# A change to a kernel

A Trainium2 kernel in raw Bass. Each change is traced through the code before it is run; then its result is given, and at the end why.

## The inputs

The reference program's inputs, by name, type and shape:

~~~text
x: float32 [3125, 256]
src: int32 [50000]
dst: int32 [50000]
edge_type_64: int32 [50000]
L0_gnn_fc1_w: float32 [256, 256]
L0_gnn_attn_l1: float32 [8, 32]
L0_gnn_attn_r1: float32 [8, 32]
L0_gnn_bias1: float32 [256]
L0_gnn_fc2_w: float32 [256, 256]
L0_gnn_attn_l2: float32 [1, 256]
L0_gnn_attn_r2: float32 [1, 256]
L0_gnn_bias2: float32 [256]
L0_gnn_wb0: float32 [256, 256]
L0_gnn_bb0: float32 [256]
L0_gnn_wb1: float32 [256, 512]
L0_gnn_bb1: float32 [256]
L1_gnn_query_emb: float32 [256]
L1_gnn_Wq: float32 [256, 256]
L1_gnn_bq: float32 [256]
L1_gnn_Wk: float32 [256, 256]
L1_gnn_bk: float32 [256]
L1_gnn_Wv: float32 [256, 256]
L1_gnn_bv: float32 [256]
L1_gnn_rel_w: float32 [64, 64]
L1_gnn_Wo: float32 [256, 256]
L1_gnn_bo: float32 [256]
L1_gnn_gamma: float32 [256]
L1_gnn_beta: float32 [256]
~~~

## The kernel

This version passes the check below. Parts that the changes do not touch are left out, as marked.

~~~python
import numpy as np
import concourse.bass as bass
from concourse import mybir
from contextlib import ExitStack
F32 = mybir.dt.float32
I32 = mybir.dt.int32
I16 = mybir.dt.int16
BF16 = mybir.dt.bfloat16
U8 = mybir.dt.uint8
ALU = mybir.AluOpType
ACT = mybir.ActivationFunctionType
AX = mybir.AxisListType
P = 128
N, E, D, R = 3125, 50000, 256, 64
BLOCKS = -(-N // P)
# ... lines 16 to 18 left out
GROUP = 8
SLOTS = 4
STEP = GROUP * SLOTS
ITEMS = -(-(TILES + BLOCKS - 1) // STEP) * STEP
GROUPS = ITEMS // GROUP
TURNS = ITEMS // STEP
ICH = -(-ITEMS // P)
LAST = ITEMS - (ICH - 1) * P
H1, H2, H3 = 8, 1, 4
UB = 5
PIECE = 23
# ... lines 30 to 35 stand in the diff
CREDIT = GROUP // QUAD + 1
SUM_BANKS = 4
PAIR = 2 * GROUP + 4
WIDE = D + H1
CHUNK = STEP
CHUNKS = TURNS
LANES = CHUNK // 2
SPAN = 2 * P
TICKS = CHUNKS - 1
# ... lines 45 to 53 left out
class Count:
    def __init__(self, sem):
        self.sem, self.n, self.turn, self.per, self.at = sem, 0, None, 0, 0
    def enter(self, turn, per):
        self.turn, self.per, self.at = turn, per, self.n
    def leave(self, turns):
        assert self.n - self.at == self.per, (self.n - self.at, self.per)
        self.n = self.at + self.per * turns
        self.turn = None
    def add(self, k=1):
        self.n += k
    def value(self):
        return self.n if self.turn is None else self.turn * self.per + self.n
def graph_layers(nc, a, out):
    ctx = ExitStack()
    with ctx:
        def sb(name, shape, dt=F32):
            return ctx.enter_context(nc.sbuf_tensor(name, shape, dt))
        def sem(name):
            return ctx.enter_context(nc.semaphore(name))
# ... lines 74 to 94 left out
        block_i = sb("block_i", [P, ITEMS], I32)
        sum_codes = sb("sum_codes", [1, GROUPS // 2 * PAIR], I32)
# ... lines 97 to 110 left out
        query = query_space[:, 0:BLOCKS * D].rearrange("p (b d) -> p b d", b=BLOCKS)
        scores = sb("scores", [P, ITEMS * H1])
        def by_item(heads):
            return scores[:, 0:ITEMS * heads].rearrange("p (h i) -> p i h", h=heads)
        rows = row_space[:, 0:SLOTS * GROUP * D].rearrange("p (s g d) -> p s g d", s=SLOTS, g=GROUP)
        bias_split = rows[0:1, 0].rearrange("p g d -> p (g d)").bitcast(BF16)[:, 0:3 * 3 * D].rearrange(
            "p (k d) -> p k d", k=3)
        more_rows = query_space.rearrange("p (s g d) -> p s g d", s=SLOTS, g=GROUP)
        row_slots = [rows[:, s] for s in range(SLOTS)] + [more_rows[:, s] for s in range(SLOTS)]
# ... lines 120 to 127 left out
        rel_sb = sb("rel_sb", [R, R])
        rel_mid = sb("rel_mid", [R, R], BF16)
        rel_stack = sb("rel_stack", [P, 2, R], BF16)
# ... lines 131 to 137 left out
        def views(*sizes):
            got, at = [], 0
            for n in sizes:
                got.append(arena[:, at:at + n])
                at += n
            assert at <= ARENA
            return got
        ps = ctx.enter_context(nc.psum_tensor("ps", [P, 8, 512], F32))
# ... lines 146 to 177 left out
        query_onehot = v[1].rearrange("p (s e) -> p s e", s=2)
        type_onehot = v[2].bitcast(BF16).rearrange("p (s e) -> p s e", s=2)
# ... lines 180 to 221 left out
        next_tile, next_column = rows[:, 0, 0, 0:P], rows[:, 0, 0, P:2 * P]
# ... lines 223 to 234 left out
        dve_step, act_step, pool_step = sem("dve_step"), sem("act_step"), sem("pool_step")
# ... lines 236 to 248 left out
        gathered = [sem(f"rows_gathered{s}") for s in range(2 * SLOTS)]
        slot_claimed = sem("rows_slot_claimed")
        parts_made = sem("attention_term_parts_made")
        rel_in = sem("relation_part_moved")
        stats_made = sem("row_statistics_made")
        slot_used = [sem(f"rows_used{s}") for s in range(2 * SLOTS)]
        bcast_in = [sem(f"item_rows_broadcast{s}") for s in range(2)]
        onehot_made = [sem(f"onehot_made{s}") for s in range(2)]
        score_mm = [sem(f"score_products_made{s}") for s in range(2)]
        score_read = [sem(f"score_products_read{s}") for s in range(2)]
        pair_mm = sem("pair_products_made")
        pair_read = sem("pair_products_read")
        seg_in = sem("segment_rows_loaded")
        seg_t = sem("score_transposes_made")
        seg_copied = sem("score_transposes_copied")
        seg_small = sem("chunk_rows_made")
        seg_dve = sem("chunk_rows_used")
        seg_exp = sem("numerators_made")
        seg_back = sem("numerators_transposed")
        weighted_made = sem("weighted_rows_made")
        logits_made, logits_t, ends_made, ends_t, stitched, carried, numer_made, shares_in, factor_in, factor_made = (
            sem("chunk_" + k) for k in ("logits_made", "logits_transposed", "lane_ends_made", "lane_ends_in_rows",
# ... lines 271 to 277 left out
        STAGES = ["items", "node1", "score1", "sum1", "node2", "score2", "soft2", "sum2",
# ... lines 279 to 284 left out
        def pipeline(fori, steps, chain=None, per_block=0):
# ... lines 286 to 298 left out
            with fori(0, BTURNS - 1) as t:
                if chain:
                    chain.enter(t, UB * per_block)
                for j in range(UB):
                    iteration(t + 1, j, False)
                if chain:
                    chain.leave(BTURNS - 1)
# ... lines 306 to 313 left out
        def block_of(buf, t, j):
            return buf[:, bass.ds(t * UB + j, 1)]
        def uses(n, s):
            return sum((GROUPS - 1 - s) // ring + 1 for ring in RINGS[0:n] if s < ring)
        x_t_d = a["x_t"].rearrange("(k p) n -> p k n", k=2)
        def halves(w):
            return w.rearrange("(k p) n -> p k n", k=2)
# ... lines 321 to 326 stand in the diff
        @block.sync
        def _(sp):
            def end():
                sp.sem_inc(phase["sp"], 1)
            sp.wait_ge(consts, 1)
            full, tail = E // P, E % P
            for k, name in enumerate(["src", "dst", "edge_type_64"]):
# ... lines 334 to 350 left out
            unsorted = sp.value_load(order_flag[0:1, 0:1], min_val=0, max_val=1)
            with sp.If(unsorted != 0):
# ... lines 353 to 359 left out
                with nc.sync.Fori(0, full // 2) as t:
                    for k in range(2):
                        sp.wait_ge(sort_row_used[k], t + 1)
                        row = a["dst"][bass.ds(t * (2 * P) + k * P, P)]
# ... lines 364 to 376 left out
            sp.dma_start(bias_all[:, 1, :], a["bb0"].broadcast_to([P, D])).then_inc(weights_in[0], 16)
# ... lines 378 to 385 left out
            def load_xt(stage_no):
                def go(t, j):
                    if not early(t, j, UB):
                        sp.wait_ge(node_mm, nth_block(t, j, stage_no, 1 - UB))
                    sp.dma_start(x_t[:, j], x_t_d[:, :, bass.ds((t * UB + j) * P, P)]).then_inc(x_loaded[j], 16)
                return go
            def load_x(t, j):
                if not early(t, j, UB):
                    sp.wait_ge(x_used, nth_block(t, j, 0, 1 - UB))
                sp.dma_start(x_n[:, j], a["x"][bass.ds((t * UB + j) * P, P), :]).then_inc(x_loaded[j], 16)
            def load_v(t, j):
                if not early(t, j, UB):
                    sp.wait_ge(x_used, nth_block(t, j, 1, 1 - UB))
                sp.dma_start(stage[:, j, 1], tab_v[bass.ds((t * UB + j) * P, P), :]).then_inc(x_loaded[j], 16)
            def store(stage_no, *tables):
                def go(t, j):
                    sp.wait_ge(node_act, nth_block(t, j, stage_no, 1))
                    for k, table in enumerate(tables):
                        sp.dma_start(table[bass.ds((t * UB + j) * P, P), :], stage[:, j, k]).then_inc(node_stored[j], 16)
# ... lines 405 to 409 left out
            for k, name in enumerate(["attn_l1", "attn_r1"]):
                sp.dma_start(attn[:, k, :], a[name].broadcast_to([P, D])).then_inc(weights_in[0], 16)
            def store_wide(t, j):
                sp.wait_ge(node_act, nth_block(t, j, 0, 1))
                sp.dma_start(tab_feat1[bass.ds((t * UB + j) * P, P), :],
                             wide_stage[:, j, 0:WIDE]).then_inc(node_stored[j], 16)
            pipeline(nc.sync.Fori, [(0, load_xt(0)), (4, store_wide)])
            stored(BTURNS)
            end()
            def score_rows(layer, name, first):
                begin(sp, name, ["dve", "pe", "act"])
                if layer == 2:
                    sp.wait_ge(parts_made, layer + 1)
                    sp.dma_start(rel_stack[R:P, 0, :], rel_mid[:]).then_inc(rel_in, 16)
                flat = [rows_d[x].rearrange("i e -> (i e)") for x in (first, "block_dst")]
                with nc.sync.Fori(0, TURNS) as u:
                    for s in range(SLOTS):
                        sp.wait_ge(onehot_made[s % 2], nth(u, s) + (layer * HALF + 1))
                        for k in range(2):
                            row = flat[k][bass.ds(u * (STEP * P // 2) + s * GROUP * P // 2, GROUP * P // 2)]
# ... lines 430 to 439 left out
            with nc.allow_non_contiguous_dma(reason="first and last keys of the lanes"):
# ... lines 441 to 448 left out
            with nc.sync.Fori(0, TURNS) as u:
                for s in range(SLOTS):
                    sp.wait_ge(onehot_made[s % 2], nth(u, s) + 1)
                    row = flat_dst[bass.ds(u * (STEP * P // 2) + s * GROUP * P // 2, GROUP * P // 2)]
# ... lines 453 to 458 left out
            sp.dma_start(bias_all[:, 1, :], a["bb1"].broadcast_to([P, D])).then_inc(weights_in[1], 16)
# ... lines 460 to 462 left out
            for k, name in enumerate(["attn_l2", "attn_r2"]):
                sp.dma_start(attn[:, k, :], a[name].broadcast_to([P, D])).then_inc(weights_in[1], 16)
            pipeline(nc.sync.Fori, [(0, load_xt(1)), (4, store(1, tab_feat2))])
# ... lines 466 to 474 left out
            sp.dma_start(bias_all[:, 0, :], a["bias2"].broadcast_to([P, D])).then_inc(weights_in[2], 16)
            sp.dma_start(query_col[:], a["query"]).then_inc(weights_in[2], 16)
# ... lines 477 to 482 left out
            pipeline(nc.sync.Fori, [(0, load_x), (4, store(2, tab_k, tab_v))])
# ... lines 484 to 486 left out
            seg_rows("soft3", H3, P // H3)
# ... lines 488 to 490 left out
            for k, name in enumerate(["gamma", "beta"]):
                sp.dma_start(bias_all[:, k, :], a[name].broadcast_to([P, D])).then_inc(weights_in[3], 16)
# ... lines 493 to 497 left out
            def store_out(t, j):
# ... lines 499 to 501 left out
                sp.dma_start(out[bass.ds((t * UB + j) * P, m), :], stage[0:m, j, 0]).then_inc(node_stored[j], 16)
            pipeline(nc.sync.Fori, [(0, load_v), (5, store_out)])
            stored(5 * BTURNS)
        @block.gpsimd
        def _(pool):
            step = Count(pool_step)
            def did(ins):
                ins.then_inc(pool_step, 1)
                step.add()
                pool.wait_ge(pool_step, step.value())
# ... lines 512 to 514 left out
            pool.sem_inc(consts, 1)
            for credit in slot_used + onehot_made + score_read + sort_row_used:
                pool.sem_inc(credit, 1)
            pool.sem_inc(sum_mm, CREDIT)
# ... lines 519 to 521 left out
            did(nc.gpsimd.memset(rows[:, 0, 0, 0:2 * P], 0.0))
# ... lines 523 to 540 left out
            did(nc.gpsimd.tensor_scalar(minus_type_no[:], part_no[:], float(R), float(R), ALU.is_ge, ALU.mult))
            did(nc.gpsimd.tensor_tensor(minus_type_no[:], minus_type_no[:], part_no[:], ALU.subtract))
            pool.sem_inc(consts, 1)
            pool.wait_ge(order_known, 1)
            unsorted = pool.value_load(order_flag[0:1, 0:1], min_val=0, max_val=1)
            with pool.If(unsorted != 0):
# ... lines 547 to 549 left out
                with nc.gpsimd.Fori(0, TILES) as t:
                    pool.wait_ge(sort_scattered, t * 16)
                    nc.gpsimd.tensor_copy(sort_record[:, 0:4], sort_cols[:, :, bass.ds(t, 1)]).then_inc(sort_copied, 1)
                    pool.wait_ge(sort_copied, t + 2)
                    pool.sem_inc(sort_ready, 1)
# ... lines 555 to 558 left out
                pool.sem_inc(sort_done, 1)
            def gathers(n, table, name):
                ring, turns, rest = RINGS[n], (GROUPS - 1) // RINGS[n], (GROUPS - 1) % RINGS[n] + 1
                pool.wait_ge(phase["sp"], STAGES.index(name) + 1)
                def indices(u, s):
                    for k in (s, s + 1):
                        pool.wait_ge(gathered[k], u * (16 * GROUP) + (uses(n, k) * 16 * GROUP))
                    nc.gpsimd.tensor_copy(
                        index_slot[:, s:s + 2].rearrange("p s g -> p (s g)"),
                        src_i[:, bass.ds(u * (ring * GROUP) + s * GROUP, 2 * GROUP)]).then_inc(pool_step, 1)
                def gather(u, s, ends):
                    if s % 2 == 0:
                        pool.wait_ge(pool_step, u * (ring // 2) + (s // 2 + 1 + step.n))
# ... lines 572 to 575 left out
                    pool.wait_ge(slot_used[s], u + (uses(n, s) + 1))
                    pool.sem_inc(slot_claimed, 1)
                    for g in range(GROUP):
# ... lines 579 to 581 left out
                        ).then_inc(gathered[s], 16)
                indices(0, 0)
                with nc.gpsimd.Fori(0, turns) as u:
# ... lines 585 to 588 left out
                step.add(GROUPS // 2)
# ... lines 590 to 594 left out
        def _(pe):
            def end():
                pe.sem_inc(phase["pe"], 1)
# ... lines 598 to 636 left out
                pe.wait_ge(x_loaded[j], (t + 1) * 16)
                products_free(t, j, 0)
                for k in range(2):
                    nc.tensor.matmul(ps[:, product_bank(j), :], x_t[:, j, k, :], w_a[:, k, 0:2 * D],
                                     start=k == 0, stop=k == 1)
                terms(x_t, j).then_inc(node_mm, 1)
            pipeline(nc.tensor.Fori, [(0, node1_products)])
# ... lines 644 to 652 stand in the diff
                return banks, [pe.snap(r, min_val=0, max_val=3 * BLOCKS) for r in regs[2 * GROUP:PAIR]]
            def gat_scores(layer, name, heads):
                begin(pe, name, ["dve", "act", "sp"])
                w = BLOCKS * heads
                er_blocks = er_parts[:, 0:3 * w].rearrange("p (b x) -> p b x", b=BLOCKS)
                pe.wait_ge(parts_made, layer + 1)
                with nc.tensor.Fori(0, TURNS) as u:
                    for s in range(SLOTS):
                        if s % 2 == 0:
                            pair = blocks(u, s)
                        bs = pair[s % 2 * GROUP:][0:GROUP]
                        pe.wait_ge(onehot_made[s % 2], nth(u, s) + (layer * HALF + 2))
                        pe.wait_ge(score_read[s % 2], nth(u, s) + (layer * HALF + 1))
                        for g in range(GROUP):
                            bank, at = s % 2 * 4 + g // 2, g % 2 * D
                            e = slice(g * P, (g + 1) * P)
                            for k in range(3):
                                nc.tensor.matmul(ps[:, bank, at:at + w], onehot_t[:, s % 2, 0, e],
                                                 el_parts[:, k, 0:w], start=k == 0, stop=k == 2)
                            last = nc.tensor.matmul(ps[:, bank, at + w:at + w + 3 * heads], onehot_t[:, s % 2, 1, e],
                                                    er_blocks[:, bass.ds(bs[g], 1), :].rearrange("p a x -> p (a x)"),
                                                    start=True, stop=True)
                        last.then_inc(score_mm[s % 2], 1)
                for s in range(2):
                    pe.wait_ge(score_mm[s], (layer + 1) * HALF)
                end()
# ... lines 679 to 706 stand in the diff
                begin(pe, name, ["dve", "act"])
                each = ITEMS // chunks
                m = heads * chunks
                for j in range(each):
                    last = nc.tensor.transpose(ps[0:m, j // 4, j % 4 * P:(j % 4 + 1) * P],
                                               scores[:, j:ITEMS * heads:each], ident[:])
# ... lines 713 to 730 left out
            def sums(n, name, heads, width):
                begin(pe, name, ["dve", "act"])
                with nc.tensor.Fori(0, TURNS) as u:
                    for s in range(SLOTS):
                        if s % 2 == 0:
                            banks, cleared = sum_banks(u, s)
                        bs = banks[s % 2 * GROUP:][0:GROUP]
                        pe.wait_ge(weighted_made, u * SLOTS + (s + 1 + n * GROUPS))
                        for g in range(GROUP):
                            if g % 4 == 0:
                                pe.wait_ge(bank_free, cleared[s % 2 * 2 + g // 4] & 127)
                            last = nc.tensor.matmul(
                                ps[:, SUM_BANKS:2 * SUM_BANKS][:, bass.ds(bs[g], 1), 0:width].rearrange("p a d -> p (a d)"),
# ... lines 744 to 749 left out
            def transposes(before):
                def go(t, j):
                    pe.wait_ge(h_made, nth_block(t, j, before, 1))
# ... lines 753 to 756 left out
            def er_pass(name):
# ... lines 758 to 760 left out
                with nc.tensor.Fori(0, TURNS) as u:
                    for s in range(SLOTS):
                        if s % 2 == 0:
                            pair = blocks(u, s)
                        bs = pair[s % 2 * GROUP:][0:GROUP]
                        pe.wait_ge(onehot_made[s % 2], nth(u, s) + 2)
                        pe.wait_ge(score_read[s % 2], nth(u, s) + 1)
                        for g in range(GROUP):
                            last = nc.tensor.matmul(ps[:, s % 2, g * 3 * H1:(g + 1) * 3 * H1],
                                                    onehot_t[:, s % 2, 1, g * P:(g + 1) * P],
                                                    er_blocks[:, bass.ds(bs[g], 1), :].rearrange("p a x -> p (a x)"),
# ... lines 772 to 776 left out
                for s in range(2):
                    pe.wait_ge(score_mm[s], HALF)
                end()
            def chunk_sums(name):
# ... lines 781 to 806 left out
                def group_sums(c, s, banks, cleared):
                    pe.wait_ge(weighted_made, c * SLOTS + (s + 1))
                    for g in range(GROUP):
                        if g % 4 == 0:
                            pe.wait_ge(bank_free, cleared[s % 2 * 2 + g // 4] & 127)
                        last = nc.tensor.matmul(
                            ps[:, SUM_BANKS:2 * SUM_BANKS][:, bass.ds(banks[s % 2 * GROUP + g], 1), 0:AW].rearrange("p a d -> p (a d)"),
# ... lines 814 to 817 left out
                def period(c, first, last):
                    banks, cleared = sum_banks(c, 0)
                    if not first:
# ... lines 821 to 840 left out
                with nc.tensor.Fori(0, CHUNKS - 2) as u:
# ... lines 842 to 850 left out
            def node2_products(t, j):
                bank = product_bank(j)
# ... lines 853 to 855 left out
                for k in range(2):
                    nc.tensor.matmul(ps[:, bank, :], h_t[:, j, k, :], w_a[:, k, 0:2 * D], start=k == 0, stop=False)
                for k in range(2):
                    nc.tensor.matmul(ps[:, bank, D:2 * D], x_t[:, j, k, :], w_b[:, k, :], start=False, stop=k == 1)
                terms(h_t, j).then_inc(node_mm, 1)
            pipeline(nc.tensor.Fori, [(0, transposes(0)), (1, node2_products)])
# ... lines 862 to 886 left out
            def final_products(t, j):
                at = ps[:, product_bank(j), 0:D]
# ... lines 889 to 892 left out
                nc.tensor.matmul(at, ones_parts[:], bias_parts[:, 0:D], start=False, stop=True).then_inc(node_mm, 1)
            pipeline(nc.tensor.Fori, [(0, transposes(2)), (1, final_products)])
        @block.scalar
        def _(act):
            step = Count(act_step)
            def did(ins):
                ins.then_inc(act_step, 1)
                step.add()
                act.wait_ge(act_step, step.value())
            def end():
                act.sem_inc(phase["act"], 1)
# ... lines 904 to 907 left out
            def copy_transposes(before, bias=None, func=ACT.Identity, keep=False):
                def go(t, j):
                    act.wait_ge(t_made, nth_block(t, j, before, 1))
                    if keep:
                        nc.scalar.copy(block_of(base, t, j), h_n[:, j:j + 1])
                    if not early(t, j, UB):
                        act.wait_ge(node_mm, nth_block(t, j, before + 1, 1 - UB))
# ... lines 915 to 953 left out
            def sums(n, name, heads, width):
# ... lines 955 to 962 left out
                for bank in range(SUM_BANKS):
                    clear(bank).then_inc(bank_free, 1)
                for b in range(BLOCKS):
                    last_quad = act.value_load((quads_i if n else ticked_i)[0:1, b:b + 1], min_val=0,
                                               max_val=QUADS + TICKS)
# ... lines 968 to 974 left out
            def deviation(before, at):
                def go(t, j):
                    act.wait_ge(variance[at], nth_block(t, j, before, 1))
                    nc.scalar.activation(small[:, j, 16 * at + 8:16 * at + 9], small[:, j, 16 * at + 7:16 * at + 8],
                                         ACT.Sqrt, bias=eps_col[:]).then_inc(deviated[at], 1)
# ... lines 980 to 1008 left out
            def pair_onehots(u, s, first=False):
                z = s % 2
                act.wait_ge(bcast_in[z], nth(u, s) * 32 + (32 + broadcasts(2)))
                if not first:
                    act.wait_ge(pair_mm, u * (2 * SLOTS) + 2 * (s - 1))
# ... lines 1014 to 1018 left out
                nc.scalar.activation(query_onehot[:, z], query_onehot[:, z], ACT.Relu, scale=-1.0,
                                     bias=ones[:, 0:1]).then_inc(onehot_made[z], 1)
# ... lines 1021 to 1027 left out
            act.wait_ge(onehot_made[1], 3 * HALF + 1)
# ... lines 1029 to 1034 left out
        def _(dve):
            step = Count(dve_step)
            vec = nc.vector
            def did(ins):
                ins.then_inc(dve_step, 1)
                step.add()
                dve.wait_ge(dve_step, step.value())
            def then(ins):
                ins.then_inc(dve_step, 1)
                step.add()
            def all_but(k):
                dve.wait_ge(dve_step, step.value() - k)
            def end():
                dve.sem_inc(phase["dve"], 1)
            def signal(sem):
                dve.sem_inc(sem, 1)
            def sort_edges():
                inner = Count(sort_step)
                def then(ins):
                    ins.then_inc(sort_step, 1)
                    inner.add()
                    dve.wait_ge(sort_step, inner.value())
# ... lines 1057 to 1108 left out
            unsorted = dve.value_load(order_flag[0:1, 0:1], min_val=0, max_val=1)
# ... lines 1110 to 1117 left out
            signal(lo_known)
# ... lines 1119 to 1125 left out
            signal(edge_dve)
# ... lines 1127 to 1139 left out
            signal(edge_dve)
# ... lines 1141 to 1148 left out
            did(vec.tensor_copy(block_i[:], item_f[:, 1, :]))
            did(vec.tensor_scalar(sum_pairs[:, :, 0:2 * GROUP],
                                  block_i[0:1].rearrange("p (k i) -> p k i", i=2 * GROUP),
# ... lines 1152 to 1165 left out
            signal(edge_dve)
# ... lines 1167 to 1177 left out
            for m, c in ((P, slice(0, ICH - 1)), (LAST, slice(ICH - 1, ICH))):
# ... lines 1179 to 1185 left out
            signal(edge_dve)
            end()
            def attention_columns(k, count, heads):
                dve.wait_ge(weights_in[k], 16 * count)
                for side in range(2):
                    did(vec.tensor_tensor(tmp_n[:, 0:2, :], w_a[:, :, 0:D],
                                          attn[:, side:side + 1, :].broadcast_to([P, 2, D]), ALU.mult))
                    did(vec.tensor_reduce(w_el[:, :, side, 0:heads],
                                          tmp_n[:, 0:2, :].rearrange("p k (h d) -> p k h d", h=heads), AX.X, ALU.add))
                signal(edge_dve)
            begin(dve, "node1", ["pe", "act", "sp"])
            attention_columns(0, 5, H1)
            def residual(stage_no):
                def go(t, j):
                    dve.wait_ge(node_act, nth_block(t, j, stage_no, 1))
                    vec.tensor_tensor(block_of(base, t, j), ps[:, product_bank(j), D:2 * D].unsqueeze(1),
                                      bias_all[:, 1:2, :], ALU.add).then_inc(node_dve, 1)
                return go
            pipeline(vec.Fori, [(0, residual(0))])
# ... lines 1205 to 1212 left out
            def onehots(layer, u, s):
                z = s % 2
                dve.wait_ge(bcast_in[z], nth(u, s) * 32 + (32 + broadcasts(layer)))
                vec.tensor_scalar(onehot_t[:, z], bcast[:, z], part_no[:], None,
                                  ALU.is_equal).then_inc(onehot_made[z], 1)
            def gat_scores(layer, name, heads, own_onehots):
# ... lines 1219 to 1224 left out
                signal(parts_made)
                if own_onehots:
                    onehots(layer, 0, 0)
                    onehots(layer, 0, 1)
# ... lines 1229 to 1231 left out
                def hot(u, s):
                    then(vec.tensor_tensor(
                        hi_onehot[:, s % 2, :, 0:BLOCKS],
                        iota_free[:, 0:BLOCKS].unsqueeze(1).broadcast_to([P, GROUP, BLOCKS]),
                        src_hi[:, bass.ds(u * STEP + s * GROUP, GROUP)].unsqueeze(2).broadcast_to([P, GROUP, BLOCKS]),
                        ALU.is_equal))
                def turn(u, ends):
                    for s in range(SLOTS):
                        z = s % 2
                        dve.wait_ge(score_mm[z], nth(u, s) + (layer * HALF + 1))
                        all_but(0)
                        got = ps[:, z * 4:z * 4 + 4, :].rearrange("p q (i x) -> p (q i) x", i=2)[:, :, 0:PICKS * heads]
                        picked = product[:, z, :, 0:PICKS * heads].rearrange("p i (h b) -> p i h b", h=heads)
                        then(vec.tensor_tensor(picked, got.rearrange("p i (b h) -> p i h b", h=heads),
                                               hi_onehot[:, z, :, 0:PICKS].unsqueeze(2).broadcast_to(
                                                   [P, GROUP, heads, PICKS]), ALU.mult))
                        if ends and s == SLOTS - 1:
                            all_but(0)
                        else:
                            hot(u + (s + 1) // SLOTS, (s + 1) % SLOTS)
                            all_but(1)
                        signal(score_read[z])
                        vec.tensor_reduce(by_item(heads)[:, bass.ds(u * STEP + s * GROUP, GROUP), :], picked,
                                          AX.X, ALU.add)
                        if own_onehots and not (ends and s + 2 >= SLOTS):
                            onehots(layer, u + (s + 2) // SLOTS, (s + 2) % SLOTS)
                hot(0, 0)
                all_but(0)
                with vec.Fori(0, TURNS - 1) as u:
                    step.enter(u, SLOTS * 2)
                    turn(u, False)
                    step.leave(TURNS - 1)
                turn(TURNS - 1, True)
                did(vec.memset(chunk_col[:, 0:1], 0.0))
                e = scores[:, 0:ITEMS * heads]
                did(vec.scalar_tensor_tensor(e, e, 0.2, e, ALU.mult, ALU.max))
                end()
            def pair_scores(layer, name):
# ... lines 1270 to 1314 stand in the diff
                begin(dve, name, ["pe", "act"])
                each, m = ITEMS // chunks, heads * chunks
                L = each * P
                dst, score, gap, top = (b[0:m] for b in seg)
                dve.wait_ge(seg_in, 16 * (rows_before + heads))
                did(vec.memset(gap[:, 0:1], -BIG))
                did(vec.memset(gap[:, L:L + 1], -BIG))
# ... lines 1322 to 1329 left out
                signal(seg_dve)
                dve.wait_ge(seg_small, 2 * n + 1)
                did(vec.tensor_copy(chunk_row[:, 0:4, 0:m], ps[0:1, 0, :].rearrange("p (k c) -> p k c", k=4)[:, :, 0:m]))
                head_top, tail_top, head_dst, tail_dst, whole, joint, a0, b0, before, after, a1, b1 = (
# ... lines 1334 to 1345 left out
                did(vec.tensor_tensor_scan(before, a0, b0, -BIG, ALU.add, ALU.max))
                did(vec.tensor_tensor_scan(after[:, ::-1], a1[:, ::-1], b1[:, ::-1], -BIG, ALU.add, ALU.max))
                signal(seg_dve)
# ... lines 1349 to 1356 left out
                signal(seg_dve)
# ... lines 1358 to 1360 left out
            def sums(n, name, heads, width, nth_pass):
                begin(dve, name, ["pe", "act"])
                ring, turns, rest = RINGS[nth_pass], GROUPS // RINGS[nth_pass], GROUPS % RINGS[nth_pass]
# ... lines 1364 to 1366 left out
                shares = by_item(heads) if heads == H1 else in_psum.rearrange("p (h i) -> p i h", h=heads)
                def build(u, s):
                    z = s % 2
                    first = u * (ring * GROUP) + s * GROUP
                    share = shares[:, bass.ds(first, GROUP), :]
                    dve.wait_ge(sum_mm, u * (ring * GROUP // QUAD) + ((s - 1) * GROUP // QUAD + n * QUADS + TICKS + CREDIT))
                    vec.tensor_tensor(
                        onehot[:, z], ps[:, SHARE_BANK:SHARE_BANK + 1, IOTA_AT:IOTA_AT + P].broadcast_to([P, GROUP, P]),
                        block_dst[:, bass.ds(first, GROUP)].unsqueeze(2).broadcast_to([P, GROUP, P]),
                        ALU.is_equal)
                    dve.wait_ge(gathered[s], u * (16 * GROUP) + ((uses(nth_pass, s) + 1) * 16 * GROUP))
                    vec.tensor_tensor(weighted[:, z, :, 0:D].rearrange("p i (h d) -> p i h d", h=heads),
                                      row_slots[s].rearrange("p i (h d) -> p i h d", h=heads),
                                      share.unsqueeze(3).broadcast_to([P, GROUP, heads, D // heads]),
                                      ALU.mult).then_inc(slot_used[s], 1)
                    vec.tensor_copy(weighted[:, z, :, D:D + heads], share).then_inc(weighted_made, 1)
                with vec.Fori(0, turns) as u:
# ... lines 1384 to 1387 left out
                dve.wait_ge(weighted_made, (n + 1) * GROUPS)
# ... lines 1389 to 1394 left out
            def mean_rows(t, j, heads):
                did(vec.tensor_tensor(h_n[:, j].rearrange("p (h d) -> p h d", h=heads),
                                      block_of(acc, t, j)[:, 0, 0:D].rearrange("p (h d) -> p h d", h=heads),
                                      block_of(inv_sum, t, j)[:, 0, 0:heads].unsqueeze(2).broadcast_to(
                                          [P, heads, D // heads]), ALU.mult))
            def slot_free(t, j, before):
                if not early(t, j, UB):
                    dve.wait_ge(t_made, nth_block(t, j, before, 1 - UB))
            def er_pass(name):
# ... lines 1404 to 1406 left out
                signal(parts_made)
                def dst_onehots(u, s):
                    z = s % 2
                    dve.wait_ge(bcast_in[z], nth(u, s) * 16 + 16)
                    vec.tensor_scalar(onehot_t[:, z, 1], bcast[:, z, 1], part_no[:], None,
                                      ALU.is_equal).then_inc(onehot_made[z], 1)
                def read(u, s):
                    z = s % 2
                    dve.wait_ge(score_mm[z], nth(u, s) + 1)
                    vec.tensor_reduce(by_item(H1)[:, bass.ds(u * STEP + s * GROUP, GROUP), :],
# ... lines 1417 to 1424 left out
                with vec.Fori(0, TURNS - 2) as u:
# ... lines 1426 to 1428 left out
                for s in range(SLOTS):
                    read(TURNS - 1, s)
                    if s < 2:
                        dst_onehots(TURNS - 1, s + 2)
                for z in range(2):
                    dve.wait_ge(score_read[z], HALF + 1)
# ... lines 1435 to 1438 left out
            def lane_tables():
# ... lines 1440 to 1473 left out
                signal(cross_known)
            def chunk_sums(name):
# ... lines 1476 to 1484 left out
                def make_logits(c, turn, half):
# ... lines 1486 to 1488 left out
                    for s in range(SLOTS):
                        dve.wait_ge(gathered[half * SLOTS + s], turn * (16 * GROUP) + 16 * GROUP)
# ... lines 1491 to 1551 left out
                def rescale(c):
# ... lines 1553 to 1555 left out
                    bank = dve.value_load(sum_codes[0:1, bass.ds(c * (2 * PAIR) + (2 * GROUP - 1 - PAIR), 1)], min_val=0,
                                          max_val=SUM_BANKS - 1)
# ... lines 1558 to 1566 left out
                def build(c, half, g):
# ... lines 1568 to 1577 left out
                    vec.tensor_tensor(weighted[:, z, :, 0:D].rearrange("p i (h d) -> p i h d", h=H1),
                                      wide_rows[:, half * SLOTS + g, :, 0:D].rearrange("p i (h d) -> p i h d", h=H1),
                                      share.unsqueeze(3).broadcast_to([P, GROUP, H1, D // H1]),
                                      ALU.mult).then_inc(slot_used[half * SLOTS + g], 1)
# ... lines 1582 to 1612 left out
                dve.wait_ge(weighted_made, GROUPS)
# ... lines 1614 to 1809 left out
~~~

## The check

Each version is built for the chip and then run in the instruction-level simulator with its race detector on. The run must end, and the outputs must be finite and agree with the reference within bounds. A version can fail by a data race, a semaphore race, a deadlock, NaN or inf, wrong values, a read of memory that it has not written, or a refusal by the build. The simulator fills memory that was never written with NaN and refuses most reads of bytes that still belong to an earlier tile.

## Change 1, to the kernel above

~~~diff
--- before.py
+++ after.py
@@ -30,6 +30,9 @@
 ROW = 16
 RINGS = [2 * SLOTS, 2 * SLOTS, SLOTS, 2 * SLOTS]
 BTURNS = BLOCKS // UB
+TRIO = 12
+TRIOS = GROUPS // TRIO
+HALVES = 3
 PICKS = BLOCKS + 3
 QUAD = 4
 QUADS = ITEMS // QUAD
@@ -321,6 +324,8 @@
         def nth(u, s):
             return u * (SLOTS // 2) + s // 2
         HALF = GROUPS // 2
+        def relation_of(h):
+            return ps[:, 2 * HALVES + h % 2, h // 2 % 2 * (2 * P):h // 2 % 2 * (2 * P) + GROUP // 2 * R]
         TR_BANK, W_BANK, ROW_BANK = 0, 1, 2
         def broadcasts(layer):
             return 16 * HALF + 32 * HALF * (layer - 1) if layer else 0
@@ -644,9 +649,11 @@
             pe.wait_ge(node_mm, BLOCKS)
             end()
             regs = [pe.alloc_register(f"pe_block{g}") for g in range(PAIR)]
+            def item_blocks(first):
+                pe.load(regs[0:2 * GROUP], block_i[0:1, bass.ds(first, 2 * GROUP)])
+                return [pe.snap(r, min_val=0, max_val=BLOCKS - 1) for r in regs[0:2 * GROUP]]
             def blocks(u, s):
-                pe.load(regs[0:2 * GROUP], block_i[0:1, bass.ds(u * STEP + s * GROUP, 2 * GROUP)])
-                return [pe.snap(r, min_val=0, max_val=BLOCKS - 1) for r in regs[0:2 * GROUP]]
+                return item_blocks(u * STEP + s * GROUP)
             def sum_banks(u, s):
                 pe.load(regs, sum_codes[0:1, bass.ds(u * (SLOTS // 2 * PAIR) + s // 2 * PAIR, PAIR)])
                 banks = [pe.snap(r, min_val=0, max_val=SUM_BANKS - 1) for r in regs[0:2 * GROUP]]
@@ -679,28 +686,33 @@
             def pair_scores(layer, name):
                 begin(pe, name, ["dve", "act", "sp"])
                 pe.wait_ge(rel_in, 16)
-                with nc.tensor.Fori(0, TURNS) as u:
-                    for s in range(SLOTS):
+                def group(u, s, bs):
+                    pe.wait_ge(onehot_made[s % 2], u * (TRIO // 2) + (s // 2 + layer * HALF + 2))
+                    for half in range(2):
+                        h = 2 * s + half
+                        pe.wait_ge(pair_read, u * (2 * TRIO) + (h + 1))
+                        items = [(i, half * (GROUP // 2) + i) for i in range(GROUP // 2)]
+                        for i, g in items:
+                            e = slice(g * P, (g + 1) * P)
+                            relation = relation_of(h)[:, i * R:(i + 1) * R]
+                            nc.tensor.matmul(relation, type_onehot[:, s % 2, e], rel_stack[:, 0, :],
+                                             start=True, stop=False)
+                            nc.tensor.matmul(relation, type_onehot[0:R, s % 2, e], rel_stack[0:R, 1, :],
+                                             start=False, stop=True)
+                        for i, g in items:
+                            bank, at = h % HALVES * 2 + i // 2, i % 2 * D
+                            last = nc.tensor.matmul(ps[:, bank, at:at + D], query_onehot[:, s % 2, g * P:(g + 1) * P],
+                                                    query[:, bass.ds(bs[g], 1), :].rearrange("p a d -> p (a d)"),
+                                                    start=True, stop=True)
+                        last.then_inc(pair_mm, 1)
+                def groups_of(u, k):
+                    for s in range(k):
                         if s % 2 == 0:
-                            pair = blocks(u, s)
-                        bs = pair[s % 2 * GROUP:][0:GROUP]
-                        pe.wait_ge(onehot_made[s % 2], nth(u, s) + (layer * HALF + 2))
-                        for half in range(2):
-                            pe.wait_ge(pair_read, u * (2 * SLOTS) + (2 * s + half + 1))
-                            items = [(i, half * (GROUP // 2) + i) for i in range(GROUP // 2)]
-                            for i, g in items:
-                                e = slice(g * P, (g + 1) * P)
-                                relation = ps[:, 4 + half, i * R:(i + 1) * R]
-                                nc.tensor.matmul(relation, type_onehot[:, s % 2, e], rel_stack[:, 0, :],
-                                                 start=True, stop=False)
-                                nc.tensor.matmul(relation, type_onehot[0:R, s % 2, e], rel_stack[0:R, 1, :],
-                                                 start=False, stop=True)
-                            for i, g in items:
-                                bank, at = 2 * half + i // 2, i % 2 * D
-                                last = nc.tensor.matmul(ps[:, bank, at:at + D], query_onehot[:, s % 2, g * P:(g + 1) * P],
-                                                        query[:, bass.ds(bs[g], 1), :].rearrange("p a d -> p (a d)"),
-                                                        start=True, stop=True)
-                            last.then_inc(pair_mm, 1)
+                            pair = item_blocks(u * (TRIO * GROUP) + s * GROUP)
+                        group(u, s, pair[s % 2 * GROUP:][0:GROUP])
+                with nc.tensor.Fori(0, TRIOS) as u:
+                    groups_of(u, TRIO)
+                groups_of(TRIOS, GROUPS - TRIOS * TRIO)
                 pe.wait_ge(pair_mm, 2 * GROUPS)
                 end()
             def soft(n, name, heads, chunks):
@@ -1270,45 +1282,50 @@
                 begin(dve, name, ["pe", "act"])
                 split([rel_stack[0:R, 0, :], rel_mid[:], rel_stack[0:R, 1, :]], rel_sb[:], rel_sb[:])
                 signal(parts_made)
-                dve.sem_inc(pair_read, 2)
+                dve.sem_inc(pair_read, HALVES)
                 def reduce_scores(u, s):
-                    vec.tensor_reduce(by_item(H3)[:, bass.ds(u * STEP + s * GROUP, GROUP), :],
+                    vec.tensor_reduce(by_item(H3)[:, bass.ds(u * (TRIO * GROUP) + s * GROUP, GROUP), :],
                                       pair_product[:, s % 2].rearrange("p i (h d) -> p i h d", h=H3), AX.X, ALU.add)
                 def multiply(u, s, reduce_before):
-                    z = s % 2
-                    dve.wait_ge(gathered[s], u * (16 * GROUP) + ((uses(2, s) + 1) * 16 * GROUP))
+                    z, slot = s % 2, s % SLOTS
+                    dve.wait_ge(gathered[slot], u * (TRIO // SLOTS * 16 * GROUP) + (
+                        (s // SLOTS + uses(2, slot) + 1) * 16 * GROUP))
                     for half in range(2):
+                        h = 2 * s + half
                         items = slice(half * (GROUP // 2), (half + 1) * (GROUP // 2))
-                        dve.wait_ge(pair_mm, u * (2 * SLOTS) + (2 * s + half + 1))
+                        dve.wait_ge(pair_mm, u * (2 * TRIO) + (h + 1))
                         then(vec.tensor_tensor(
                             pair_product[:, z, items, :].rearrange("p i (h d) -> p i h d", h=H3),
-                            rows[:, s, items, :].rearrange("p i (h d) -> p i h d", h=H3),
-                            ps[:, 4 + half, 0:GROUP // 2 * R].rearrange("p (i d) -> p i d", d=R).unsqueeze(2).broadcast_to(
+                            rows[:, slot, items, :].rearrange("p i (h d) -> p i h d", h=H3),
+                            relation_of(h).rearrange("p (i d) -> p i d", d=R).unsqueeze(2).broadcast_to(
                                 [P, GROUP // 2, H3, R]), ALU.add))
                         all_but(0)
                         if half:
-                            signal(slot_used[s])
+                            signal(slot_used[slot])
+                        q_banks = ps[:, h % HALVES * 2:h % HALVES * 2 + 2, :]
                         vec.tensor_tensor(pair_product[:, z, items, :], pair_product[:, z, items, :],
-                                          ps[:, 2 * half:2 * half + 2, :].rearrange("p q (i d) -> p (q i) d", i=2),
+                                          q_banks.rearrange("p q (i d) -> p (q i) d", i=2),
                                           ALU.mult).then_inc(pair_read, 1)
                         if half == 0 and reduce_before:
                             reduce_scores(*reduce_before)
                     return u, s
-                def turn(u, first):
-                    before = None if first else (u - 1, SLOTS - 1)
-                    for s in range(SLOTS):
+                def groups_of(u, k, first):
+                    before = None if first else (u - 1, TRIO - 1)
+                    for s in range(k):
                         if before:
-                            dve.wait_ge(pair_read, u * (2 * SLOTS) + (2 * s + 2))
+                            dve.wait_ge(pair_read, u * (2 * TRIO) + (2 * s + HALVES))
                         before = multiply(u, s, before)
-                step.enter(0, 2 * SLOTS)
-                turn(0, True)
+                    return before
+                step.enter(0, 2 * TRIO)
+                groups_of(0, TRIO, True)
                 step.leave(1)
-                with vec.Fori(0, TURNS - 1) as u:
-                    step.enter(u, 2 * SLOTS)
-                    turn(u + 1, False)
-                    step.leave(TURNS - 1)
-                dve.wait_ge(pair_read, 2 * GROUPS + 2)
-                reduce_scores(TURNS - 1, SLOTS - 1)
+                with vec.Fori(0, TRIOS - 1) as u:
+                    step.enter(u, 2 * TRIO)
+                    groups_of(u + 1, TRIO, False)
+                    step.leave(TRIOS - 1)
+                last = groups_of(TRIOS, GROUPS - TRIOS * TRIO, False)
+                dve.wait_ge(pair_read, 2 * GROUPS + HALVES)
+                reduce_scores(*last)
                 did(vec.memset(chunk_col[:, 0:1], 0.0))
                 end()
             def soft(n, name, heads, chunks, rows_before):
~~~

### Trace

1. The diff, hunk by hunk.
   - Constants TRIO = 12, TRIOS = GROUPS // 12 and HALVES = 3.
   - `relation_of(h)`: PSUM bank 6 + h%2, columns from (h//2%2)*256, width 256.
   - PE `item_blocks(first)`: the body of `blocks`, loading `block_i` at a given first item.
   - PE `pair_scores`: twelve groups per trip plus a tail. Query products go to banks h%3*2 and the next, relations to `relation_of(h)`. Touches onehot_made, pair_read and pair_mm.
   - DVE `pair_scores`: pair_read credit 2 becomes 3. `rows` slot is s % SLOTS. gathered, pair_mm and slot_used indices, the step counts and the last reduce change.

2. Sizes. BLOCKS = 25. 50000 edges make 391 tiles, and 391 + 24 = 415 rounds up to ITEMS = 416. So GROUPS = 52, TURNS = 13, HALF = 26. TRIOS = 4 and the tail is 52 - 48 = 4 groups. Does the cover fit? 4*12 + 4 = 52 groups, 104 halves. The last `item_blocks` start is 4*96 + 2*8 = 400, reading 16 items to 416. The last reduce, (4, 3), writes 408 to 415. Both are in bounds.

3. PE one-hot wait: `u * (TRIO // 2) + (s // 2 + layer * HALF + 2)`. Group 0 gives layer*26 + 2. Group 13 (u=1, s=1) gives 6 + 0 + 2, and the old form at u=3, s=1 gave 6 + 0 + 2. Group 51 (u=4, s=3) gives 24 + 1 + 2, against 12*2 + 1 + 2. Parity of the global group equals s % 2 because 12 is even. ACT's printed `act.wait_ge(pair_mm, u * (2 * SLOTS) + 2 * (s - 1))` counts two pair_mm per group, and the new PE loop still gives two. This agrees.

4. Gather wait: `u * (TRIO // SLOTS * 16 * GROUP) + ((s // SLOTS + uses(2, slot) + 1) * 16 * GROUP)`. One use adds 128. Group 12 (u=1, s=0): 3*128 + (uses+1)*128, the fourth use of slot 0, as group 12 = 3*4 requires. Group 23 (u=1, s=11, slot 3): 384 + (2+uses+1)*128, the sixth use. Group 51: 12*128 + (uses+1)*128, the thirteenth. `signal(slot_used[slot])` follows `all_but(0)` after the second half's relation add, which is the last read of that row slot. The ring is released correctly.

5. Step accounting: each group calls `then` twice, so twelve groups give 24 = 2*TRIO. First trip: enter(0, 24), leave(1). The loop runs four minus one trips, with leave(TRIOS - 1) multiplying by 3. Before the tail the count is base + 96. Tail: u = 4 is an integer, turn is None, and eight more increments arrive to 104. The assertion in `leave` holds and `all_but(0)` waits for exactly the preceding add.

6. Does the wait for the product buffer agree with the new credit? Before group s the completed halves are 2s in the trip, so pair_read is 3 + u*24 + 2s. The wait is `u * (2 * TRIO) + (2 * s + HALVES)`, the same value. For s=1, u=0 it is 5. At the end it is 104 + 3 = 107. Reduce operations therefore start after both multiplies of their group have completed, and the same wait plus queued reduce precedes reuse of a `pair_product` parity two groups later. The deferred reduce stays in its old position.

7. Query banks. h%3*2 gives 0-1, 2-3, 4-5. A trip has 24 halves, and 24%3 = 0, so the rotation continues across trips. PE at half h waits `pair_read >= h + 1`; with 3 credits that means halves 0 to h-3 are complete. Half h overwrites banks last read by half h-3. Examples: h=3 waits for 4, given by the multiply of half 0; first half of trip 1, h=24, waits for 25, given by half 21. Bank by bank, the query side is ordered.

8. Relation columns. 24%4 = 0, so h mod 4 also continues. Locations: h=0 bank 6 columns 0-255; h=1 bank 7 columns 0-255; h=2 bank 6 columns 256-511; h=3 bank 7 columns 256-511; h=4 bank 6 columns 0-255 again. Half 4 may write once halves 0 and 1 are complete, so bytes are never overwritten early. The first matmul's start clears only written bits, and each item's pair of matmuls is adjacent, so the finished sums keep their data.

9. Are the banks, rather than the bytes, also separated? PE at half 2 waits for pair_read >= 3, met at once by `dve.sem_inc(pair_read, HALVES)`. It then writes bank 6 columns 256-511, up to partition 127. DVE's first relation add waits only for pair_mm >= 1, after half 0, and reads bank 6 columns 0-255 on the same partitions. After half 0 signals, PE produces half 1 and enters half 2 as soon as one-hot group 1 is ready. No wait holds half 2 until the read of half 0 completes.

10. Middle case: DVE's multiply of half 9 brings pair_read to 3 + 10 = 13. PE at h=12 waits for 13 and starts relations in bank 6. DVE's next PSUM access is the add of half 10, whose pair_mm >= 11 can be long satisfied, and `relation_of(10)` is bank 6 + 0. Thus the same increment releases a PE write and lets DVE proceed to a read in one bank. The tail has the same shape: h=6 against h=4. Before the change, two credits and banks 4 + half made PE wait until the preceding user of the bank had completed.

11. Can another wait close it? The one-hot wait comes from ACT, whose printed condition is pair_mm, not pair_read. The DVE buffer wait concerns its own past multiplies. Neither orders PE half h after DVE's add of half h-2. The Trainium skill's PSUM page says TensorE writing and VectorE reading one bank and quadrant together is a collision even at disjoint columns, and that guarding must be by bank and quadrant. Disjoint 256-column halves give no protection.

12. Remaining operands: DVE add has one SBUF and one PSUM input; the query multiply likewise. Relation float32 width 256 stays in one bank. Banks 6 and 7 are entered after PE's begin on dve, act and sp; some stage bodies are left out, but nothing printed keeps data there.

13. Counts, slots and bounds close. The open fault is the relation bank shared by halves h and h-2 under a credit of three, in the first trip and later. The forecast is an unordered PE write and DVE read of one PSUM bank; finite correct values would be expected if the checker compared only bytes, which is the remaining uncertainty.

Verdict before the run: it fails with a data race (chance of passing: 17 in 100).

### Result

The version failed with a data race.

~~~text
PsumBankConflict: PSUM bank conflict (core 0): DVE READ(ps) and the earlier PE WRITE(ps) both use PSUM bank 6, partitions 0-31, and nothing orders them: the earlier instruction is PE instruction #3612 and engine DVE is only synchronized with PE instructions through #3597.
Prior Instruction I-5544 :  PE Matmult out=[dt.float32@ps_set+3392:[[4096, 128], [1, 64]]] in=[dt.bfloat16@rel_stack_set:[[128, 128], [1, 64]], dt.bfloat16@arena_set+9344:[[22600, 128], [1, 128]]] start_tensor_calc=True stop_tensor_calc=False tile_size=(128, 128) tile_position=(0, 0) 
Current Instruction I-12930 : DVE TensorTensor wait:S[pair_products_made]>=1 out=[dt.float32@arena_set+5120:[[11300, 128], [1, 1024]]] in=[dt.float32@row_space_set:[[16896, 128], [1, 1024]], dt.float32@ps_set+3072:[[4096, 128], [64, 4], [0, 4], [1, 64]]] op=AluOpType.add  update:S[dve_step]++1
~~~

## Trying a fix

Step 9 found this: PE #3612, bank 6 offset 3392 (half 2, second item), against DVE's half 0 add at 3072, waiting only pair_products_made >= 1. Relation writes need half h - 2 read, pair_read >= h + 2; placing query products first keeps their three-half lead.

~~~diff
--- before.py
+++ after.py
@@ -694,15 +694,16 @@
                         items = [(i, half * (GROUP // 2) + i) for i in range(GROUP // 2)]
                         for i, g in items:
+                            bank, at = h % HALVES * 2 + i // 2, i % 2 * D
+                            nc.tensor.matmul(ps[:, bank, at:at + D], query_onehot[:, s % 2, g * P:(g + 1) * P],
+                                             query[:, bass.ds(bs[g], 1), :].rearrange("p a d -> p (a d)"),
+                                             start=True, stop=True)
+                        pe.wait_ge(pair_read, u * (2 * TRIO) + (h + 2))
+                        for i, g in items:
                             e = slice(g * P, (g + 1) * P)
                             relation = relation_of(h)[:, i * R:(i + 1) * R]
                             nc.tensor.matmul(relation, type_onehot[:, s % 2, e], rel_stack[:, 0, :],
                                              start=True, stop=False)
-                            nc.tensor.matmul(relation, type_onehot[0:R, s % 2, e], rel_stack[0:R, 1, :],
-                                             start=False, stop=True)
-                        for i, g in items:
-                            bank, at = h % HALVES * 2 + i // 2, i % 2 * D
-                            last = nc.tensor.matmul(ps[:, bank, at:at + D], query_onehot[:, s % 2, g * P:(g + 1) * P],
-                                                    query[:, bass.ds(bs[g], 1), :].rearrange("p a d -> p (a d)"),
-                                                    start=True, stop=True)
+                            last = nc.tensor.matmul(relation, type_onehot[0:R, s % 2, e], rel_stack[0:R, 1, :],
+                                                    start=False, stop=True)
                         last.then_inc(pair_mm, 1)
                 def groups_of(u, k):
~~~

With three credits, pair_read >= h + 2 means halves through h - 2 are multiplied, so their adds have left bank 6 or 7. Query banks keep the h - 3 wait. Half 0 asks for 2 and half 103 for 105, both reachable without a cycle. pair_mm still follows every product. The remaining risk is a left-out use of banks 6 and 7, or another fault that the first one hid. Chance of passing: 90 in 100.

The patched version passed the check.

The pass confirms that waiting for half h - 2 before the relation products orders banks 6 and 7; the patched version was not run on a chip. The fault is cured, with more order than needed: the wait covers the query multiply of half h - 2, though its relation add is enough. So relations lose the third credit, and only query products keep it. The column offset in `relation_of` is no longer needed.

## Why change 1 failed

The deciding rule is guarding by bank and quadrant, not by bytes; it stands in the Trainium skill's PSUM page. Before the change, two credits with the banks `4 + half` held each relation write behind the last read of its bank.

A chip is exposed to the same fault: the same page reports an error and mostly wrong read data for such an overlap. Whether the two meet in time was not run.

The trace in hindsight. Steps 9 and 10 decided it, and step 11 supplied the rule of bank and quadrant. These steps hold. The first run settles the doubt in step 13: the checker compares banks, not only bytes. The ACT wait in step 11 was read from partly printed code, and the message agrees that nothing orders the pair. The pass of the patched version showed no second fault behind the first.

To carry over. When a change deepens a PSUM ring by giving buffers different columns of one bank, count the credits against the number of banks: the writer must wait for the last reader of that bank in the quadrants it writes, not only of those columns.
